# A change to a kernel

A Trainium2 kernel in raw Bass. Each change is traced through the code before it is run; then its result is given, and at the end why.

## The inputs

From the reference program:

~~~python
kernel_name = 'mk_sandwich_d1_jaxref_r8_140a74'
~~~

The reference program's inputs, by name, type and shape:

~~~text
L0_attn_x: float32 [2, 1024, 128]
L0_attn_wq: float32 [128, 1024]
L0_attn_wk_down: float32 [128, 64]
L0_attn_wv_down: float32 [128, 64]
L0_attn_wk_up: float32 [32, 128]
L0_attn_wv_up: float32 [32, 128]
L0_attn_wo: float32 [1024, 128]
L0_ffn_gate_weight: float32 [32, 128]
L0_ffn_gate_bias: float32 [32]
L0_ffn_w_gate: float32 [32, 128, 64]
L0_ffn_w_up: float32 [32, 128, 64]
L0_ffn_w_down: float32 [32, 64, 128]
L0_ffn_shared_w_gate: float32 [128, 64]
L0_ffn_shared_w_up: float32 [128, 64]
L0_ffn_shared_w_down: float32 [64, 128]
L0_ffn_anchor_w_gate: float32 [16, 128, 32]
L0_ffn_anchor_w_up: float32 [16, 128, 32]
L0_ffn_anchor_w_down: float32 [16, 32, 128]
~~~

## The kernel

This version passes the check below. Parts that the changes do not touch are left out, as marked.

~~~python
from contextlib import ExitStack
import concourse.bass as bass
from concourse import mybir
ACT = mybir.ActivationFunctionType
ALU = mybir.AluOpType
AX = mybir.AxisListType
F32 = mybir.dt.float32
F32R = mybir.dt.float32r
BF16 = mybir.dt.bfloat16
U32 = mybir.dt.uint32
P = 128
B, T, D = 2, 1024, 128
HEADS, GROUPS, HD, LAT = 8, 2, 128, 32
REP = HEADS // GROUPS
CH = 512
TPC = CH // P
CPB = T // CH
NCH = B * CPB
NT = B * T // P
SCALE = HD ** -0.5
EPS = 1e-5
QROWS = 3 * LAT
KROWS = QROWS + 3
MASK = -1e30
E, EI = 32, 64
L, LI = 16, 32
SI = 64
EG, ETOP, GTOP = 4, 6, 2
EPG = E // EG
ET, LT = E * EI // P, L * LI // P
MT = ET + LT + 1
WROWS = 3 * E + L
ROUTED_SCALE, ANCHOR_ALPHA = 0.2, 0.1
BIG = 3.0e38
SENTINEL = 3.2e38
BLOCKS = [(b, c, g) for b in range(B) for c in range(CPB) for g in range(GROUPS)]
NB = len(BLOCKS)
SLOTS = 3
KTBUF = 3
EXP_LAG = 1
PV_LAG = 2
QRING = 3
MISC_KINDS = ("xT", "kproj", "vproj", "proj", "shift", "rb", "post_out", "post_T", "post_logits", "post_cwT", "fin_T")
ROUTE_STEPS = 6
QUIET = ("load", "wsplit", "post_add", "fin_add")
TAKES = {"xn_mom": {"ln"}, "post_out": {"ln", "misc"}, "fin_T": {"ln", "misc"}}
GIVES = {"xT": {"ln"}, "post_nrm": {"misc"}, "post_T": {"ln"}, "fin_nrm": {"misc"}, "fin_add": {"ln"}}
def make_timeline():
    line = []
    slots = 0
    held = set()
    agenda = []
    def put(ev):
        line.append(ev)
        held.update(TAKES.get(ev[0], ()))
        held.difference_update(GIVES.get(ev[0], ()))
    def chain(*steps):
        agenda.append([slots + steps[0][0], list(steps)])
    def may(ev):
        needs = set(TAKES.get(ev[0], ()))
        if ev[0] in MISC_KINDS:
            needs.add("misc")
        return not needs & held
    def tick(limit=1):
        for c in list(agenda):
            while c[1] and c[0] <= slots and may(c[1][0][1]):
                ev = c[1][0][1]
                loud = ev[0] not in QUIET
                if loud and limit == 0:
                    break
                limit -= loud
                put(ev)
                c[1].pop(0)
                if c[1]:
                    c[0] = slots + c[1][0][0]
            if not c[1]:
                agenda.remove(c)
    def slot(ev):
        nonlocal slots
        put(ev)
        slots += 1
        if ev[0] == "p1":
            exps.append([slots + EXP_LAG, ev[1:]])
        while exps and exps[0][0] <= slots:
            put(("exp", *exps.pop(0)[1]))
        if ev[0] == "p2" and ev[3] == 1:
            n, kt = ev[1:3]
            steps = [(0, ("pv", n, kt))]
            if kt == block_kts(n) - 1:
                steps.append((2, ("yl", n)))
                if BLOCKS[n][2] == GROUPS - 1:
                    steps += post(n // GROUPS)
            pvs.append([slots + PV_LAG, steps])
        if pvs and pvs[0][0] <= slots:
            steps = pvs.pop(0)[1]
            put(steps[0][1])
            if steps[1:]:
                agenda.insert(0, [slots + steps[1][0], steps[1:]])
        tick()
    def post(m):
        return ([(1, ("post_out", m)), (2, ("post_mom", m)), (2, ("post_nrm", m)), (0, ("post_add", m)), (3, ("post_mom2", m)),
                 (2, ("post_nrm2", m)), (2, ("post_T", m)), (3, ("post_logits", m)), (2, ("route", m, 0))]
                + [(1, ("route", m, r)) for r in range(1, ROUTE_STEPS)] + [(2, ("post_cwT", m))])
    def tokens(c):
        return [(1, ("xn_mom", c)), (2, ("xn_nrm", c)), (2, ("xT", c)), (2, ("kproj", c)), (2, ("vproj", c))]
    pvs = []
    exps = []
    def p1(n):
        width = 1 if BLOCKS[n][1] else 2
        return [("p1", n, i, j, width) for i in range(TPC) for j in range(0, REP, width)]
    for ev in [("xn_mom", 0), ("xn_nrm", 0), ("xT", 0), ("setup_T",), ("kproj", 0), ("setup_am",), ("proj", 0), ("vproj", 0), ("load", 0)]:
        put(ev)
    chain((2, ("proj", 1)))
    chain(*tokens(1))
    for ev in p1(0):
        slot(ev)
    while exps:
        put(("exp", *exps.pop(0)[1]))
    chain((0, ("split", 0)), (1, ("shift", 0)), (1, ("rs", 0)), (1, ("rb", 0)))
    while any(c[1][0][1][0] in ("split", "shift", "rs", "rb") for c in agenda):
        slots += 1
        tick(2)
    for n in range(NB):
        a = [("p2", n, kt, p) for kt in range(block_kts(n)) for p in range(2)]
        b = p1(n + 1) if n + 1 < NB else []
        if n + 2 < NB:
            chain((1, ("proj", n + 2)))
        if n < 2:
            chain(*tokens(n + 2))
        if n in (2, 4):
            which = n // 2 - 1
            chain(*[(2, ("wsplit", which, t)) for t in range(0, MT, 3)], *([(0, ("load", 1))] if which == 0 else []))
        tail = 4 if len(a) == 8 else 6
        lead = len(a) - tail
        done = 0
        for x, ev in enumerate(a):
            want = len(b) if x >= lead else -(-len(b) * (x + 1) // lead)
            while done < want:
                slot(b[done])
                done += 1
                if done == len(b):
                    agenda.insert(0, [slots + 1, [(0, ("split", n + 1)), (1, ("shift", n + 1)), (1, ("rs", n + 1)), (2, ("rb", n + 1))]])
            slot(ev)
    while pvs:
        slots += 1
        steps = pvs.pop(0)[1]
        put(steps[0][1])
        if steps[1:]:
            agenda.insert(0, [slots + steps[1][0], steps[1:]])
    while any(c[1][0][1][0] == "yl" for c in agenda):
        slots += 1
        tick()
    for k in range(NCH * MT + 2):
        if k < NCH * MT:
            put(("gu", k // MT, k % MT))
        if k >= 2:
            m, t = divmod(k - 2, MT)
            put(("down", m, t))
            if t == MT - 1:
                put(("fin_copy", m))
                chain((2, ("fin_T", m)), (3, ("fin_mom", m)), (2, ("fin_nrm", m)), (0, ("fin_add", m)))
        slots += 2
        tick()
    while agenda:
        slots += 1
        tick()
    return line
def block_kts(n):
    return TPC * (BLOCKS[n][1] + 1)
TIMELINE = make_timeline()
SLOT_ORDER = [e for e in TIMELINE if e[0] in ("p1", "p2")]
SLOT = {ev: u for u, ev in enumerate(SLOT_ORDER)}
EXP = {("p1" if ev[0] == "exp" else "p2", *ev[1:]): k for k, ev in enumerate(e for e in TIMELINE if e[0] in ("exp", "p2"))}
P1_LAST = {ev[1]: ev for ev in SLOT_ORDER if ev[0] == "p1"}
MISC = {ev: k for k, ev in enumerate(e for e in TIMELINE if e[0] in MISC_KINDS)}
P1 = {ev: k for k, ev in enumerate(e for e in TIMELINE if e[0] == "p1")}
KT = {ev: k for k, ev in enumerate(e for e in TIMELINE if e[0] == "pv")}
LN = {ev: k for k, ev in enumerate(e for e in TIMELINE if e[0] in ("xn_mom", "post_mom", "post_mom2", "fin_mom"))}
WSPLITS = range(0, MT, 3)
def build(nc, x, wq, wk_down, wv_down, wk_up, wv_up, wo, gate_weight, gate_bias, w_gate, w_up, w_down,
          shared_w_gate, shared_w_up, shared_w_down, anchor_w_gate, anchor_w_up, anchor_w_down, out):
    with ExitStack() as ctx:
        def sb(name, shape, dt=F32):
            return ctx.enter_context(nc.sbuf_tensor(name, shape, dt))
        def sem(name):
            return ctx.enter_context(nc.semaphore(name))
        x_sb = sb("x_sb", [P, NT, D])
        xT_hi = sb("xT_hi", [P, NT * P], F32R)
        xT_lo = sb("xT_lo", [P, NT * P], F32R)
        kst = sb("kst", [P, GROUPS, B * T], F32R)
        qst = sb("qst", [P, QRING, REP, CH], F32R)
        v_sb = sb("v_sb", [P, NT, GROUPS * LAT])
        q_hi = sb("q_hi", [P, CH], F32R)
        q_lo = sb("q_lo", [P, CH], F32R)
        k_hi = sb("k_hi", [GROUPS * LAT, CH], F32R)
        k_lo = sb("k_lo", [GROUPS * LAT, CH], F32R)
        probs = sb("probs", [P, KTBUF, REP, CH])
        ylat = sb("ylat", [P, GROUPS, CH])
        raw = sb("raw", [P, 3 * HEADS * HD])
        w_hi = sb("w_hi", [P, 2, MT, P], F32R)
        w_lo = sb("w_lo", [P, 2, MT, P], F32R)
# ... lines 202 to 206 left out
        smallT = sb("smallT", [P, 3 * E])
        a_s = sb("a_s", [P, HEADS * LAT])
        a_hi = sb("a_hi", [P, HEADS * LAT], F32R)
        a_lo = sb("a_lo", [P, HEADS * LAT], F32R)
        m_sb = sb("m_sb", [P, GROUPS, D])
        gwT_hi = sb("gwT_hi", [P, E], F32R)
        gwT_lo = sb("gwT_lo", [P, E], F32R)
# ... lines 214 to 224 left out
        rsum = sb("rsum", [P, TPC, REP])
        rsum_w = sb("rsum_w", [P, TPC, REP, LAT])
        nm_rest = sb("nm_rest", [P, 2, TPC, REP])
        nm3 = sb("nm3", [P, TPC, 3, REP], BF16)
        shift_rows = sb("shift_rows", [3 * REP, 2, CH], F32R)
        rb = sb("rb", [P, 2, CH])
        stats = sb("stats", [P, TPC, 6])
        mv = sb("mv", [P, TPC, 2])
# ... lines 233 to 254 left out
        cwT = sb("cwT", [WROWS, NCH, CH], BF16)
        moe = probs[:].rearrange("p a j n -> p (a j) n")
        oT = moe[:, 6, :]
        y_out = ylat[:].rearrange("p r (t d) -> p r t d", d=D)
# ... lines 259 to 262 left out
        ps = ctx.enter_context(nc.psum_tensor("ps", [P, 6, CH], F32))
        acc = ctx.enter_context(nc.psum_tensor("acc", [P, CH], F32))
        misc = ctx.enter_context(nc.psum_tensor("misc", [P, CH], F32))
        misc_bf = misc[:].bitcast(BF16)
        def slot(u):
            return ps[:, 2 * (u % SLOTS):2 * (u % SLOTS) + 2, :]
# ... lines 269 to 299 left out
        pv_done = sem("pv_done")
# ... lines 301 to 315 left out
        HILO = {ev: k for k, ev in enumerate(e for e in TIMELINE if e[0] in ("xT", "kproj", "proj", "post_T"))}
# ... lines 317 to 320 left out
        def _(sp):
            def load_inner(experts, anchors, shared):
                sp.dma_start(w_raw[:, 0:ET, :].rearrange("p t (e i) -> p (t e) i", i=EI), experts.rearrange("e d i -> d e i")).then_inc(gu_w_in, 16)
                sp.dma_start(w_raw[:, ET:ET + LT, :].rearrange("p t (e i) -> p (t e) i", i=LI), anchors.rearrange("e d i -> d e i")).then_inc(gu_w_in, 16)
                for r in range(2):
                    sp.dma_start(w_raw[:, MT - 1, SI * r:SI * r + SI], shared).then_inc(gu_w_in, 16)
            for c in range(NCH):
                if c == 1:
                    sp.dma_start(wkv[:, 0:GROUPS * LAT], wk_down).then_inc(kv_w_in, 16)
                    sp.dma_start(wkv[:, GROUPS * LAT:], wv_down).then_inc(kv_w_in, 16)
                    sp.dma_start(small[:, 0, :], wk_up).then_inc(up_w_in, 16)
                    sp.dma_start(small[:, 1, :], wv_up).then_inc(up_w_in, 16)
# ... lines 333 to 340 left out
            for ev in TIMELINE:
# ... lines 342 to 345 left out
                elif ev == ("load", 1):
                    sp.wait_ge(split_done, len(WSPLITS))
                    load_inner(w_up, anchor_w_up, shared_w_up)
                elif kind == "kproj":
                    c = ev[1]
                    sp.wait_ge(lo_ready, HILO[ev] + 1)
                    for g in range(GROUPS):
                        rows = slice(LAT * g, LAT * g + LAT)
                        for r, part in enumerate((k_hi, k_lo, k_hi)):
                            sp.dma_start(kst[LAT * r:LAT * r + LAT, g, CH * c:CH * c + CH].bitcast(F32), part[rows, :].bitcast(F32)).then_inc(k_in[c], 16)
                elif kind == "proj":
                    n = ev[1]
                    sp.wait_ge(lo_ready, HILO[ev] + 1)
                    if n >= QRING:
                        last = n - QRING
                        sp.wait_ge(slot_full, SLOT["p2", last, block_kts(last) - 1, 1] + 1)
                    for r, part in enumerate((q_hi, q_hi, q_lo)):
                        for j in range(REP):
                            sp.dma_start(qst[LAT * r:LAT * r + LAT, n % QRING, j, :].bitcast(F32), part[LAT * j:LAT * j + LAT, :].bitcast(F32)).then_inc(q_in[n % QRING], 16)
                elif kind == "shift":
                    n = ev[1]
# ... lines 367 to 376 left out
        def _(pool):
            links = [0]
            def link(ins):
                links[0] += 1
                ins.then_inc(pool_link, 1)
                pool.wait_ge(pool_link, links[0])
# ... lines 383 to 386 left out
            def rstd_of(ev):
                pool.wait_ge(var_ready, LN[ev] + 1)
                link(nc.gpsimd.tensor_scalar(var_eps[:], mv[:, :, 1], EPS, None, ALU.add))
                nc.gpsimd.tensor_tensor(rstd[:], var_eps[:], half[:].to_broadcast([P, TPC]), ALU.pow).then_inc(rstd_ready, 1)
# ... lines 391 to 413 left out
            nc.gpsimd.iota(anchor_lo[:], pattern=[[E // L, L]], base=0, channel_multiplier=0,
                           allow_small_or_imprecise_dtypes=True).then_inc(consts, 1)
            link(nc.gpsimd.memset(lower[:], 0.0))
            nc.gpsimd.affine_select(out=lower[:], in_=lower[:], compare_op=ALU.is_ge, fill=1.0, base=0,
# ... lines 418 to 420 left out
            nc.gpsimd.tensor_scalar(wd[:, ET:ET + LT, :], wd[:, ET:ET + LT, :], ANCHOR_ALPHA, None, ALU.mult).then_inc(anchors_scaled, 1)
            for ev in TIMELINE:
                kind = ev[0]
                if ev in LN and ev not in (("xn_mom", 0), ("xn_mom", 1)):
                    rstd_of(ev)
                elif kind == "post_add":
# ... lines 427 to 436 left out
                elif kind == "wsplit":
                    _, a, t = ev
                    if t == 0:
                        pool.wait_ge(gu_w_in, 16 * 4 * (a + 1))
                    ts = slice(t, min(MT, t + 3))
                    link(nc.gpsimd.tensor_copy(w_hi[:, a, ts, :], w_raw[:, ts, :]))
                    nc.gpsimd.tensor_tensor(w_lo[:, a, ts, :], w_raw[:, ts, :], w_hi[:, a, ts, :].bitcast(F32), ALU.subtract).then_inc(split_done, 1)
        CONSTS = 10
        @block.scalar
        def _(act):
            def evacuate_hi(ev, dst, src):
                act.wait_ge(misc_full, MISC[ev] + 1)
                nc.scalar.activation(dst, src, ACT.Copy).then_inc(hi_ready, 1)
            for ev in TIMELINE:
                kind = ev[0]
                if kind == "setup_T":
                    act.wait_ge(wT_full, 2)
                    nc.scalar.activation(wqT, ps[:, 0:2, :].rearrange("p a (h d) -> p (a h) d", d=D), ACT.Copy).then_inc(wqT_ready, 1)
                elif kind in ("xT", "post_T"):
                    c = ev[1]
                    evacuate_hi(ev, xT_hi[:, CH * c:CH * c + CH], misc[:])
                elif kind == "kproj":
                    c = ev[1]
                    if c >= 1:
                        act.wait_ge(k_in[c - 1], 16 * 3 * GROUPS)
                    evacuate_hi(ev, k_hi[:], misc[0:GROUPS * LAT, :])
                elif kind == "proj":
                    n = ev[1]
                    if n >= 1:
                        act.wait_ge(q_in[(n - 1) % QRING], 16 * 3 * REP * ((n - 1) // QRING + 1))
                    evacuate_hi(ev, q_hi[:], misc[:])
                elif kind == "exp":
                    _, n, i, j, width = ev
                    p1 = ("p1", *ev[1:])
                    keys = CH * BLOCKS[n][1] + P * (i + 1)
                    act.wait_ge(nmax_ready, P1[p1] + 1)
                    for r in range(width):
                        scores = slot(SLOT[p1]).rearrange("p a n -> p (a n)")[:, CH * r:CH * r + keys]
                        last = nc.scalar.activation(scores, scores, ACT.Exp, bias=nmax[:, n % 2, i, j + r:j + r + 1],
                                                    accum_out=sums[:, n % 2, i, j + r:j + r + 1])
                    last.then_inc(slot_free, 1)
                elif kind == "p2":
                    _, n, kt, p = ev
                    u = SLOT[ev]
                    off = P * max(0, kt - TPC * BLOCKS[n][1])
                    k = KT["pv", n, kt]
                    act.wait_ge(slot_full, u + 1)
                    if k >= KTBUF:
                        act.wait_ge(pv_done, k - KTBUF + 1)
                    nc.scalar.activation(probs[:, k % KTBUF, 2 * p:2 * p + 2, off:CH], slot(u)[:, :, 0:CH - off], ACT.Exp).then_inc(slot_free, 1)
                elif kind == "post_logits":
                    act.wait_ge(misc_full, MISC[ev] + 1)
                    nc.scalar.activation(enx[:].rearrange("p t e -> p (t e)"), misc[:, 0:TPC * E], ACT.Exp, scale=-1.0).then_inc(logits_read, 1)
                elif kind == "gu":
                    _, m, t = ev
                    k = MT * m + t
                    rows = SI if t == MT - 1 else P
                    act.wait_ge(gu_full, k + 1)
                    if k == 0:
                        act.wait_ge(pv_done, len(KT))
                    nc.scalar.activation(moe[0:rows, k % 2, :], ps[0:rows, 3 * (k % 2), :], ACT.Silu).then_inc(silu_ready, 1)
                elif kind == "fin_copy":
                    m = ev[1]
                    act.wait_ge(down_done, MT * (m + 1))
                    if m >= 1:
                        act.wait_ge(misc_full, MISC["fin_T", m - 1] + 1)
                    nc.scalar.activation(oT, acc[:], ACT.Copy).then_inc(oT_ready, 1)
        @block.vector
        def _(dve):
            links = [0]
            def link(ins):
                links[0] += 1
                ins.then_inc(vec_link, 1)
                dve.wait_ge(vec_link, links[0])
            def moments(src):
                for t in range(TPC):
                    last = nc.vector.bn_stats(stats[:, t, :], src[:, t, :])
                link(last)
                for t in range(TPC):
                    last = nc.vector.bn_aggr(mv[:, t, :], stats[:, t, :])
                last.then_inc(var_ready, 1)
            def normalise(ev, mom, src):
                k = NORMED[ev]
                dve.wait_ge(rstd_ready, LN[mom] + 1)
                if k:
# ... lines 522 to 526 left out
                    elif before == "post_nrm2":
                        dve.wait_ge(misc_full, MISC["post_T", m] + 1)
                    else:
                        dve.wait_ge(y_ready, m + 1)
                for t in range(TPC):
# ... lines 532 to 534 left out
            def evacuate_lo(ev, dst, src, hi):
                dve.wait_ge(misc_full, MISC[ev] + 1)
                dve.wait_ge(hi_ready, HILO[ev] + 1)
                nc.vector.tensor_tensor(dst, src, hi.bitcast(F32), ALU.subtract).then_inc(lo_ready, 1)
            def halves(dst_hi, dst_lo, src):
                link(nc.vector.tensor_copy(dst_hi, src))
                return nc.vector.tensor_tensor(dst_lo, src, dst_hi.bitcast(F32), ALU.subtract)
            for ev in TIMELINE:
# ... lines 543 to 556 left out
                elif kind == "setup_am":
                    dve.wait_ge(small_ready, 1)
                    link(halves(gwT_hi[:], gwT_lo[:], smallT[:, 2 * E:3 * E]))
                    dve.wait_ge(am_full, 1)
                    link(nc.vector.tensor_scalar(a_s[:], ps[:, 3, 0:HEADS * LAT], SCALE, None, ALU.mult))
                    link(halves(a_hi[:], a_lo[:], a_s[:]))
                    dve.wait_ge(am_full, 2)
                    nc.vector.tensor_copy(m_sb[:].rearrange("p g d -> p (g d)"), ps[:, 4, 0:GROUPS * D]).then_inc(setup_done, 1)
                elif kind == "xT":
                    c = ev[1]
                    evacuate_lo(ev, xT_lo[:, CH * c:CH * c + CH], misc[:], xT_hi[:, CH * c:CH * c + CH])
                elif kind == "kproj":
                    c = ev[1]
                    evacuate_lo(ev, k_lo[:], misc[0:GROUPS * LAT, :], k_hi[:])
                elif kind == "proj":
                    n = ev[1]
                    evacuate_lo(ev, q_lo[:], misc[:], q_hi[:])
                elif kind == "vproj":
                    c = ev[1]
                    dve.wait_ge(misc_full, MISC[ev] + 1)
                    nc.vector.tensor_copy(v_sb[:, TPC * c:TPC * c + TPC, :].rearrange("p t l -> p (t l)"),
                                          misc[:, 0:TPC * GROUPS * LAT]).then_inc(misc_free, 1)
                elif kind == "p1":
                    _, n, i, j, width = ev
                    u = SLOT[ev]
                    keys = CH * BLOCKS[n][1] + P * (i + 1)
                    dve.wait_ge(slot_full, u + 1)
                    if width == 1:
                        scores = slot(u).rearrange("p a n -> p (a n)")[:, 0:keys]
                    else:
                        scores = slot(u)[:, :, 0:keys]
                    nc.vector.tensor_reduce(nmax[:, n % 2, i, j:j + width], scores, AX.X, ALU.max, negate=True).then_inc(nmax_ready, 1)
                elif kind == "split":
                    n = ev[1]
                    dve.wait_ge(nmax_ready, P1[P1_LAST[n]] + 1)
                    if n >= 1:
                        dve.wait_ge(misc_full, MISC["shift", n - 1] + 1)
                    left = nmax[:, n % 2]
                    for part in range(3):
# ... lines 596 to 600 left out
                        link(nc.vector.tensor_tensor(nm_rest[:, part], left, nm3[:, :, part, :], ALU.subtract))
                        left = nm_rest[:, part]
                elif kind == "shift":
                    n = ev[1]
                    dve.wait_ge(misc_full, MISC[ev] + 1)
                    if n >= 2:
                        dve.wait_ge(shift_in[(n - 2) % QRING], 48 * ((n - 2) // QRING + 1))
                    nc.vector.tensor_copy(shift_rows[:, n % 2, :], misc[0:3 * REP, :]).then_inc(shift_ready, 1)
                elif kind == "rs":
                    n = ev[1]
                    dve.wait_ge(slot_free, EXP[P1_LAST[n]] + 1)
                    link(nc.vector.reciprocal(rsum[:], sums[:, n % 2]))
                    if n >= 1:
                        dve.wait_ge(misc_full, MISC["rb", n - 1] + 1)
                    nc.vector.tensor_copy(rsum_w[:], rsum[:].unsqueeze(3).to_broadcast([P, TPC, REP, LAT])).then_inc(rsum_ready, 1)
                elif kind == "rb":
                    n = ev[1]
                    dve.wait_ge(misc_full, MISC[ev] + 1)
                    if n >= 2:
                        dve.wait_ge(ylat_ready, n - 1)
                    nc.vector.tensor_copy(rb[:, n % 2, :], misc[:]).then_inc(misc_free, 1)
                elif kind == "yl":
                    n = ev[1]
                    b, c, g = BLOCKS[n]
                    dve.wait_ge(pv_done, KT["pv", n, block_kts(n) - 1] + 1)
                    dve.wait_ge(misc_free, FREED["rb", n] + 1)
                    if n >= GROUPS:
                        dve.wait_ge(misc_full, MISC["post_out", n // GROUPS - 1] + 1)
                    nc.vector.tensor_tensor(ylat[:, g, :], acc[:], rb[:, n % 2, :], ALU.mult).then_inc(ylat_ready, 1)
                elif kind == "post_mom":
                    m = ev[1]
                    dve.wait_ge(misc_full, MISC["post_out", m] + 1)
                    moments(misc[:].rearrange("p (t d) -> p t d", d=D))
                elif kind == "post_nrm":
                    m = ev[1]
                    normalise(ev, ("post_mom", m), misc[:].rearrange("p (t d) -> p t d", d=D))
                elif kind == "post_mom2":
                    m = ev[1]
                    dve.wait_ge(resid_ready, m + 1)
                    moments(x_sb[:, TPC * m:TPC * m + TPC, :])
                elif kind == "post_nrm2":
                    m = ev[1]
                    normalise(ev, ("post_mom2", m), x_sb[:, TPC * m:TPC * m + TPC, :])
                elif kind == "post_T":
                    m = ev[1]
                    evacuate_lo(ev, xT_lo[:, CH * m:CH * m + CH], misc[:], xT_hi[:, CH * m:CH * m + CH])
                elif kind == "route":
                    _, m, step = ev
                    if step == 0:
# ... lines 650 to 711 left out
                elif kind == "gu":
                    _, m, t = ev
                    k = MT * m + t
                    rows = SI if t == MT - 1 else P
                    bank = 3 * (k % 2)
                    dve.wait_ge(silu_ready, k + 1)
                    if k >= 2:
                        dve.wait_ge(down_done, k - 1)
                    if t == MT - 1:
                        nc.vector.tensor_tensor(moe[0:rows, 4 + k % 2, :], moe[0:rows, k % 2, :], ps[0:rows, bank + 1, :], ALU.mult).then_inc(h_ready, 1)
                    else:
                        link(nc.vector.tensor_tensor(moe[:, 2 + k % 2, :], moe[:, k % 2, :], ps[:, bank + 1, :], ALU.mult))
                        nc.vector.tensor_tensor(moe[:, 4 + k % 2, :], moe[:, 2 + k % 2, :], ps[:, bank + 2, :], ALU.mult).then_inc(h_ready, 1)
# ... lines 725 to 728 left out
                elif kind == "fin_nrm":
                    m = ev[1]
                    normalise(ev, ("fin_mom", m), misc[:].rearrange("p (t d) -> p t d", d=D))
        @block.tensor
        def _(pe):
            def misc_turn(ev):
# ... lines 735 to 746 left out
                elif before[0] in ("post_out", "fin_T"):
                    pe.wait_ge(normed_ready, NORMED[before[0].replace("out", "nrm").replace("T", "nrm"), before[1]] + 1)
                else:
                    pe.wait_ge(misc_free, FREED[before] + 1)
            def three(dst, lhs, rhs):
                nc.tensor.matmul(dst, lhs[0], rhs[0], start=True, stop=False)
                nc.tensor.matmul(dst, lhs[0], rhs[1], start=False, stop=False)
                return nc.tensor.matmul(dst, lhs[1], rhs[0], start=False, stop=True)
            for ev in TIMELINE:
                kind = ev[0]
                if kind == "setup_T":
                    pe.wait_ge(up_w_in, 16 * 3)
                    for r in range(3):
                        last = nc.tensor.transpose(ps[:, 2, E * r:E * r + E], small[:, r, :], ident[0:E, 0:E])
                    last.then_inc(wT_full, 1)
                    pe.wait_ge(attn_w_in, 16 * 2)
                    for h in range(HEADS):
                        last = nc.tensor.transpose(ps[:, h // 4, D * (h % 4):D * (h % 4) + D], wq_sb[:, HD * h:HD * h + HD], ident[:])
                    last.then_inc(wT_full, 1)
                elif kind == "setup_am":
                    pe.wait_ge(wqT_ready, 1)
                    pe.wait_ge(small_ready, 1)
                    for h in range(HEADS):
                        last = nc.tensor.matmul(ps[:, 3, LAT * h:LAT * h + LAT], wqT[:, h, :], smallT[:, 0:LAT], start=True, stop=True)
                    last.then_inc(am_full, 1)
                    for h in range(HEADS):
                        g, j = h // REP, h % REP
                        last = nc.tensor.matmul(ps[LAT * j:LAT * j + LAT, 4, D * g:D * g + D], smallT[:, E:E + LAT], wo_sb[:, h, :], start=True, stop=True)
                    last.then_inc(am_full, 1)
                elif kind in ("xT", "post_T"):
                    if kind == "xT" and ev[1] == 0:
                        pe.wait_ge(consts, 1)
                    pe.wait_ge(normed_ready, NORMED["xn_nrm" if kind == "xT" else "post_nrm2", ev[1]] + 1)
                    misc_turn(ev)
                    for t in range(TPC):
                        last = nc.tensor.transpose(misc[:, P * t:P * t + P], normed[:, t, :], ident[:])
                    last.then_inc(misc_full, 1)
                elif kind == "kproj":
                    c = ev[1]
                    cols = slice(CH * c, CH * c + CH)
                    misc_turn(ev)
                    if c == 0:
                        pe.wait_ge(wkv_ready, 1)
                    pe.wait_ge(lo_ready, HILO["xT", c] + 1)
                    three(misc[:], (wkv_hi[:], wkv_lo[:]), (xT_hi[:, cols], xT_lo[:, cols])).then_inc(misc_full, 1)
                elif kind == "vproj":
                    c = ev[1]
                    misc_turn(ev)
                    wv = slice(GROUPS * LAT, 2 * GROUPS * LAT)
                    for t in range(TPC):
                        cols = slice(CH * c + P * t, CH * c + P * t + P)
                        last = three(misc[:, GROUPS * LAT * t:GROUPS * LAT * (t + 1)], (xT_hi[:, cols], xT_lo[:, cols]), (wkv_hi[:, wv], wkv_lo[:, wv]))
                    last.then_inc(misc_full, 1)
                elif kind == "proj":
                    n = ev[1]
                    b, c, g = BLOCKS[n]
                    m = CPB * b + c
                    cols = slice(CH * m, CH * m + CH)
                    heads = slice(REP * LAT * g, REP * LAT * (g + 1))
                    misc_turn(ev)
                    if n == 0:
                        pe.wait_ge(setup_done, 1)
                    pe.wait_ge(lo_ready, HILO["xT", m] + 1)
                    three(misc[:], (a_hi[:, heads], a_lo[:, heads]), (xT_hi[:, cols], xT_lo[:, cols])).then_inc(misc_full, 1)
                elif kind == "p1":
                    _, n, i, j, width = ev
                    b, c, g = BLOCKS[n]
                    u = SLOT[ev]
                    keys = CH * c + P * (i + 1)
                    if (i, j) == (0, 0):
                        pe.wait_ge(q_in[n % QRING], 16 * 3 * REP * (n // QRING + 1))
                        for cc in range(c + 1):
                            pe.wait_ge(k_in[CPB * b + cc], 16 * 3 * GROUPS)
                        pe.wait_ge(consts, 6)
                    if u >= SLOTS:
                        pe.wait_ge(slot_free, EXP[SLOT_ORDER[u - SLOTS]] + 1)
                    for r in range(width):
                        lhs = qst[0:QROWS, n % QRING, j + r, P * i:P * i + P]
                        for h in range(c + 1):
                            cols = min(CH, keys - CH * h)
                            at = T * b + CH * h
                            nc.tensor.matmul(slot(u)[:, r + h, 0:cols], lhs, kst[0:QROWS, g, at:at + cols], start=True, stop=(h < c))
                        last = nc.tensor.matmul(slot(u)[:, r + c, P * i:P * i + P], ident_bf[:], mask1[:], start=False, stop=True)
                    last.then_inc(slot_full, 1)
                elif kind == "shift":
                    n = ev[1]
                    misc_turn(ev)
                    pe.wait_ge(nm3_ready, n + 1)
                    for i in range(TPC):
                        last = nc.tensor.matmul(misc[0:3 * REP, P * i:P * i + P], nm3[:, i].rearrange("p a j -> p (a j)"), ident_bf[:], start=True, stop=True)
                    last.then_inc(misc_full, 1)
                elif kind == "rb":
                    n = ev[1]
                    misc_turn(ev)
                    pe.wait_ge(rsum_ready, n + 1)
                    for i in range(TPC):
                        last = nc.tensor.transpose(misc[:, P * i:P * i + P], rsum_w[:, i].rearrange("p j l -> p (j l)"), ident[:])
                    last.then_inc(misc_full, 1)
                elif kind == "p2":
                    _, n, kt, p = ev
                    b, c, g = BLOCKS[n]
                    u = SLOT[ev]
                    diag = kt >= TPC * c
                    off = P * max(0, kt - TPC * c)
                    if (kt, p) == (0, 0):
                        pe.wait_ge(shift_in[n % QRING], 48 * (n // QRING + 1))
                    pe.wait_ge(slot_free, EXP[SLOT_ORDER[u - SLOTS]] + 1)
                    at = T * b + P * kt
                    for r in range(2):
                        j = 2 * p + r
                        last = nc.tensor.matmul(slot(u)[:, r, 0:CH - off], kst[0:KROWS, g, at:at + P], qst[0:KROWS, n % QRING, j, off:CH], start=True, stop=not diag)
                        if diag:
                            last = nc.tensor.matmul(slot(u)[:, r, 0:P], ident_bf[:], mask2[:], start=False, stop=True)
                    last.then_inc(slot_full, 1)
                elif kind == "pv":
                    _, n, kt = ev
                    b, c, g = BLOCKS[n]
                    k = KT[ev]
                    off = P * max(0, kt - TPC * c)
                    pe.wait_ge(slot_free, EXP["p2", n, kt, 1] + 1)
                    if kt == 0 and n >= 1:
                        pe.wait_ge(ylat_ready, n)
                    if kt == 0:
                        for cc in range(c + 1):
                            pe.wait_ge(misc_free, FREED["vproj", CPB * b + cc] + 1)
                    for j in range(REP):
                        last = nc.tensor.matmul(acc[LAT * j:LAT * j + LAT, off:CH], v_sb[:, (T // P) * b + kt, LAT * g:LAT * g + LAT], probs[:, k % KTBUF, j, off:CH],
                                                start=(kt == 0), stop=(kt == block_kts(n) - 1))
                    last.then_inc(pv_done, 1)
                elif kind == "post_out":
                    m = ev[1]
                    misc_turn(ev)
                    pe.wait_ge(ylat_ready, GROUPS * (m + 1))
                    for t in range(TPC):
                        for g in range(GROUPS):
                            last = nc.tensor.matmul(misc[:, D * t:D * t + D], ylat[:, g, P * t:P * t + P], m_sb[:, g, :], start=(g == 0), stop=(g == GROUPS - 1))
                    last.then_inc(misc_full, 1)
                elif kind == "post_logits":
                    m = ev[1]
                    misc_turn(ev)
                    pe.wait_ge(lo_ready, HILO["post_T", m] + 1)
                    for t in range(TPC):
                        cols = slice(CH * m + P * t, CH * m + P * t + P)
                        last = three(misc[:, E * t:E * t + E], (xT_hi[:, cols], xT_lo[:, cols]), (gwT_hi[:], gwT_lo[:]))
                    last.then_inc(misc_full, 1)
                elif kind == "post_cwT":
                    m = ev[1]
                    misc_turn(ev)
                    pe.wait_ge(weights_ready, m + 1)
                    for t in range(TPC):
                        last = nc.tensor.transpose(misc_bf[0:WROWS, P * t:P * t + P], weights[:, t, :], ident_bf[:])
                    last.then_inc(misc_full, 1)
                elif kind == "gu":
                    _, m, t = ev
                    k = MT * m + t
                    bank = 3 * (k % 2)
                    cols = slice(CH * m, CH * m + CH)
                    if k == 0:
                        pe.wait_ge(split_done, 2 * len(WSPLITS))
                        pe.wait_ge(slot_free, len(SLOT))
                    if t == 0:
                        pe.wait_ge(cwT_ready, m + 1)
# ... lines 909 to 911 left out
                    for a in range(2):
                        last = three(ps[:, bank + a, :], (w_hi[:, a, t, :], w_lo[:, a, t, :]), (xT_hi[:, cols], xT_lo[:, cols]))
                    if t < MT - 1:
                        last = nc.tensor.matmul(ps[:, bank + 2, :], sel[:, t, :], cwT[:, m, :], start=True, stop=True)
                    last.then_inc(gu_full, 1)
                elif kind == "down":
                    _, m, t = ev
                    k = MT * m + t
                    rows = SI if t == MT - 1 else P
                    pe.wait_ge(h_ready, k + 1)
                    if k == 0:
                        pe.wait_ge(anchors_scaled, 1)
                        pe.wait_ge(ylat_ready, NB)
                    if t == 0 and m >= 1:
                        pe.wait_ge(oT_ready, m)
                    nc.tensor.matmul(acc[:], wd[0:rows, t, :], moe[0:rows, 4 + k % 2, :], start=(t == 0), stop=(t == MT - 1)).then_inc(down_done, 1)
                elif kind == "fin_T":
                    m = ev[1]
                    misc_turn(ev)
                    pe.wait_ge(oT_ready, m + 1)
                    for t in range(TPC):
                        last = nc.tensor.transpose(misc[:, P * t:P * t + P], oT[:, P * t:P * t + P], ident[:])
                    last.then_inc(misc_full, 1)
MISC_ORDER = sorted(MISC, key=MISC.get)
FREED = {ev: k for k, ev in enumerate(e for e in MISC_ORDER if e[0] in ("vproj", "rb"))}
NORMED_ORDER = [e for e in TIMELINE if e[0] in ("xn_nrm", "post_nrm", "post_nrm2", "fin_nrm")]
NORMED = {ev: k for k, ev in enumerate(NORMED_ORDER)}
_NAMES = ["attn_x", "attn_wq", "attn_wk_down", "attn_wv_down", "attn_wk_up", "attn_wv_up", "attn_wo", "ffn_gate_weight", "ffn_gate_bias",
          "ffn_w_gate", "ffn_w_up", "ffn_w_down", "ffn_shared_w_gate", "ffn_shared_w_up", "ffn_shared_w_down", "ffn_anchor_w_gate",
          "ffn_anchor_w_up", "ffn_anchor_w_down"]
def kernel(**inputs):
# ... lines 943 to 947 left out
    for name in _NAMES:
        a = np.ascontiguousarray(inputs[f"L0_{name}"])
        arrays[f"in_{name}"] = a
        args.append(nc.dram_tensor(f"in_{name}", a.shape, mybir.dt.from_np(a.dtype), kind="ExternalInput").ap())
    args.append(nc.dram_tensor("result", (B, T, D), F32, kind="ExternalOutput").ap())
# ... lines 953 to 956 left out
~~~

## The check

Each version is built for the chip and then run in the instruction-level simulator with its race detector on. The run must end, and the outputs must be finite and agree with the reference within bounds. A version can fail by a data race, a semaphore race, a deadlock, NaN or inf, wrong values, a read of memory that it has not written, or a refusal by the build. The simulator fills memory that was never written with NaN and refuses most reads of bytes that still belong to an earlier tile.

## Change 1, to the kernel above

~~~diff
--- before.py
+++ after.py
@@ -39,6 +39,7 @@
 KTBUF = 3
 EXP_LAG = 1
 PV_LAG = 2
+YL_LAG = 1
 QRING = 3
 MISC_KINDS = ("xT", "kproj", "vproj", "proj", "shift", "rb", "post_out", "post_T", "post_logits", "post_cwT", "fin_T")
 ROUTE_STEPS = 6
@@ -61,12 +62,12 @@
         if ev[0] in MISC_KINDS:
             needs.add("misc")
         return not needs & held
-    def tick(limit=1):
+    def tick(limit=1, tensor=True):
         for c in list(agenda):
             while c[1] and c[0] <= slots and may(c[1][0][1]):
                 ev = c[1][0][1]
                 loud = ev[0] not in QUIET
-                if loud and limit == 0:
+                if loud and (limit == 0 or (ev[0] in MISC_KINDS and not tensor)):
                     break
                 limit -= loud
                 put(ev)
@@ -75,6 +76,15 @@
                     c[0] = slots + c[1][0][0]
             if not c[1]:
                 agenda.remove(c)
+    def product():
+        ev = pvs.pop(0)[1]
+        put(ev)
+        n, kt, h = ev[1:]
+        if (kt, h) == (block_kts(n) - 1, 1):
+            steps = [(YL_LAG, ("yl", n))]
+            if BLOCKS[n][2] == GROUPS - 1:
+                steps += post(n // GROUPS)
+            agenda.insert(0, [slots + steps[0][0], steps])
     def slot(ev):
         nonlocal slots
         put(ev)
@@ -84,19 +94,11 @@
         while exps and exps[0][0] <= slots:
             put(("exp", *exps.pop(0)[1]))
         if ev[0] == "p2" and ev[3] == 1:
-            n, kt = ev[1:3]
-            steps = [(0, ("pv", n, kt))]
-            if kt == block_kts(n) - 1:
-                steps.append((2, ("yl", n)))
-                if BLOCKS[n][2] == GROUPS - 1:
-                    steps += post(n // GROUPS)
-            pvs.append([slots + PV_LAG, steps])
-        if pvs and pvs[0][0] <= slots:
-            steps = pvs.pop(0)[1]
-            put(steps[0][1])
-            if steps[1:]:
-                agenda.insert(0, [slots + steps[1][0], steps[1:]])
-        tick()
+            pvs.extend([slots + PV_LAG + h, ("pv", ev[1], ev[2], h)] for h in range(2))
+        due = bool(pvs) and pvs[0][0] <= slots
+        if due:
+            product()
+        tick(1, not due)
     def post(m):
         return ([(1, ("post_out", m)), (2, ("post_mom", m)), (2, ("post_nrm", m)), (0, ("post_add", m)), (3, ("post_mom2", m)),
                  (2, ("post_nrm2", m)), (2, ("post_T", m)), (3, ("post_logits", m)), (2, ("route", m, 0))]
@@ -143,10 +145,7 @@
             slot(ev)
     while pvs:
         slots += 1
-        steps = pvs.pop(0)[1]
-        put(steps[0][1])
-        if steps[1:]:
-            agenda.insert(0, [slots + steps[1][0], steps[1:]])
+        product()
     while any(c[1][0][1][0] == "yl" for c in agenda):
         slots += 1
         tick()
@@ -174,7 +173,7 @@
 P1_LAST = {ev[1]: ev for ev in SLOT_ORDER if ev[0] == "p1"}
 MISC = {ev: k for k, ev in enumerate(e for e in TIMELINE if e[0] in MISC_KINDS)}
 P1 = {ev: k for k, ev in enumerate(e for e in TIMELINE if e[0] == "p1")}
-KT = {ev: k for k, ev in enumerate(e for e in TIMELINE if e[0] == "pv")}
+PV = {ev: k for k, ev in enumerate(e for e in TIMELINE if e[0] == "pv")}
 LN = {ev: k for k, ev in enumerate(e for e in TIMELINE if e[0] in ("xn_mom", "post_mom", "post_mom2", "fin_mom"))}
 WSPLITS = range(0, MT, 3)
 def build(nc, x, wq, wk_down, wv_down, wk_up, wv_up, wo, gate_weight, gate_bias, w_gate, w_up, w_down,
@@ -479,10 +478,10 @@
                     _, n, kt, p = ev
                     u = SLOT[ev]
                     off = P * max(0, kt - TPC * BLOCKS[n][1])
-                    k = KT["pv", n, kt]
+                    k = PV["pv", n, kt, 0] // 2
                     act.wait_ge(slot_full, u + 1)
                     if k >= KTBUF:
-                        act.wait_ge(pv_done, k - KTBUF + 1)
+                        act.wait_ge(pv_done, 2 * (k - KTBUF + 1))
                     nc.scalar.activation(probs[:, k % KTBUF, 2 * p:2 * p + 2, off:CH], slot(u)[:, :, 0:CH - off], ACT.Exp).then_inc(slot_free, 1)
                 elif kind == "post_logits":
                     act.wait_ge(misc_full, MISC[ev] + 1)
@@ -493,7 +492,7 @@
                     rows = SI if t == MT - 1 else P
                     act.wait_ge(gu_full, k + 1)
                     if k == 0:
-                        act.wait_ge(pv_done, len(KT))
+                        act.wait_ge(pv_done, len(PV))
                     nc.scalar.activation(moe[0:rows, k % 2, :], ps[0:rows, 3 * (k % 2), :], ACT.Silu).then_inc(silu_ready, 1)
                 elif kind == "fin_copy":
                     m = ev[1]
@@ -622,7 +621,7 @@
                 elif kind == "yl":
                     n = ev[1]
                     b, c, g = BLOCKS[n]
-                    dve.wait_ge(pv_done, KT["pv", n, block_kts(n) - 1] + 1)
+                    dve.wait_ge(pv_done, PV["pv", n, block_kts(n) - 1, 1] + 1)
                     dve.wait_ge(misc_free, FREED["rb", n] + 1)
                     if n >= GROUPS:
                         dve.wait_ge(misc_full, MISC["post_out", n // GROUPS - 1] + 1)
@@ -859,19 +858,21 @@
                             last = nc.tensor.matmul(slot(u)[:, r, 0:P], ident_bf[:], mask2[:], start=False, stop=True)
                     last.then_inc(slot_full, 1)
                 elif kind == "pv":
-                    _, n, kt = ev
+                    _, n, kt, h = ev
                     b, c, g = BLOCKS[n]
-                    k = KT[ev]
+                    k = PV[ev] // 2
                     off = P * max(0, kt - TPC * c)
+                    half_cols = (CH - off) // 2
+                    cols = slice(off + half_cols * h, off + half_cols * (h + 1))
                     pe.wait_ge(slot_free, EXP["p2", n, kt, 1] + 1)
-                    if kt == 0 and n >= 1:
+                    if kt == 0 and h == 0 and n >= 1:
                         pe.wait_ge(ylat_ready, n)
                     if kt == 0:
                         for cc in range(c + 1):
                             pe.wait_ge(misc_free, FREED["vproj", CPB * b + cc] + 1)
                     for j in range(REP):
-                        last = nc.tensor.matmul(acc[LAT * j:LAT * j + LAT, off:CH], v_sb[:, (T // P) * b + kt, LAT * g:LAT * g + LAT], probs[:, k % KTBUF, j, off:CH],
-                                                start=(kt == 0), stop=(kt == block_kts(n) - 1))
+                        last = nc.tensor.matmul(acc[LAT * j:LAT * j + LAT, cols], v_sb[:, (T // P) * b + kt, LAT * g:LAT * g + LAT], probs[:, k % KTBUF, j, cols],
+                                                start=(kt == 0 and h == 0), stop=(kt == block_kts(n) - 1 and h == 1))
                     last.then_inc(pv_done, 1)
                 elif kind == "post_out":
                     m = ev[1]
~~~

### Trace

1. Hunks in order.
 - `YL_LAG = 1` is new.
 - `tick(limit, tensor)`: an event of `MISC_KINDS` breaks out when `tensor` is False.
 - `product()` puts one half product. After the last half it inserts `yl` (plus `post`) at the front of the agenda.
 - `slot()`: each `p2` with p=1 queues two `pv` entries at `slots + 2 + h`; a due slot calls `product()` and then `tick(1, False)`.
 - The drain `while pvs` calls `product()` only.
 - `KT` becomes `PV`, with twice the entries.
 - ACT `p2` and `gu` thresholds on `pv_done` change; so does DVE `yl`.
 - PE `pv`: column halves of `acc`, `start` only at kt=0, h=0, and `stop` at the last half.

2. Column halves. At kt=0, `off`=0, so h=0 writes 0:256 and h=1 writes 256:512. At the last kt, off=384, giving 384:448 and 448:512. Widths 256, 192, 128 and 64 per half cover every column once.

3. Does h=1 at kt=0, with start False, add onto the previous block's numbers? The Trainium skill (PSUM) says a `first_mm` matmul clears the bits over the whole 2 KiB bank in the quadrants it writes. Head j writes its own quadrant, rows 32j. Its h=0 matmul therefore clears columns 256:512 too, and h=1 finds clear bits and overwrites. Later kt add. Each quadrant gets its own start in the j loop of h=0. Closed by `start=(kt == 0 and h == 0)`.

4. Counts. Products leave `pvs` in order (kt,0),(kt,1), so `PV[...,0]` is even and `//2` is the old k. ACT reusing a `probs` buffer waits for `2 * (k - KTBUF + 1)`: k=3 waits 2, both halves of product 0. `len(PV)` = 2·48 = 96 matches the final count. `yl` waits on the h=1 index + 1. The `ylat_ready` wait at h=0 also covers h=1, since it sits in front of it on PE. All close.

5. The timeline decides the rest, since every engine walks it in order. Which slots are due? The start: `p1(0)` takes 8 slots and the first chains run to slot 12; count block 0 from 0 there. Block 0 has 8 `p2`, 8 `p1`, lead 4, tail 4: p=1 slots at counts 6, 12, 14, 16, so due counts are 8,9 and 14..19. `split(1)` goes at 12 and `shift(1)` at 13 (not due), `rs(1)` at 14. `rb(1)` is ripe at 16 and blocked through 19; `yl(0)` takes 20, `rb(1)` takes 21. `yl(1)` comes much later, so this order is fine.

6. Do tokens and projections come too late? `proj(2)` at 1, `xT(2)` at 6, `kproj(2)` at 10, `vproj(2)` at 22, `proj(3)` at 23, `xT(3)` at 24, `kproj(3)` at 26, `vproj(3)` at 30. `p1(4)` begins at 73, and `proj(4)` lands near 51. No trouble here.

7. Middle trip, block 1 into 2. Block 1 ends at 40, with due slots 38..43; `shift(2)` at 37. `rb(2)` is ripe at 40, blocked to 43; `yl(1)` takes 44 and `post_out(0)` 45, which holds misc until `post_nrm` at 49. `rb(2)` goes at 50, before `yl(2)` at 76. Block 2 has 16 `p2` and 16 `p1`, lead 10: p=1 slots at 46, 51, 56, 61, 66, 68, 70, 72. `shift(3)` at 67 is free; `rb(3)` is blocked 70..75, `yl(2)` takes 76, `rb(3)` 77. In block 3 `shift(4)` is ripe at 90, which is due, and goes at 91, still before `p2(4)` at 99. These blocks pass because the following `p1` slots leave free slots.

8. The last block has no such `p1` slots. Block 6 starts at 136 and repeats block 2: `split(7)` at 162, `shift(7)` at 163, `rs(7)` at 164, `rb(7)` ripe at 166. Block 6 p=1 slots at 162, 164, 166, 168 make 164..171 due. For n=7, `b = p1(n + 1) if n + 1 < NB else []` is empty, so its 16 `p2` run at 169..184 back to back. Their p=1 slots 170, 172, ..., 184 make 172..187 due. So every count from 164 to 187 is due.

9. Could `rb(7)` be put in any of them? Each of these slots calls `tick(1, not due)`, that is tensor False, and `rb` is in `MISC_KINDS`, so `(ev[0] in MISC_KINDS and not tensor)` breaks. Counts 185..187 run in `while pvs`, which never calls `tick`. So `rb(7)` is still on the agenda when the last half is put at 187.

10. What happens at 188? `product()` did `agenda.insert(0, ...)` with `yl(7)` ripe at 188. The loop `while any(... == "yl" ...)` runs `tick()` with limit 1. It scans the front chain first: `("yl", 7)` is loud, is put, and limit becomes 0. The `rb(7)` chain behind it then meets `limit == 0` and breaks. The timeline has `yl(7)` before `rb(7)`.

11. On DVE, `yl(7)` waits `dve.wait_ge(misc_free, FREED["rb", n] + 1)`. `FREED` has 4 `vproj` and 8 `rb`; `rb(7)` is last, index 11, so the threshold is 12. The increments printed for `misc_free` are DVE's own `vproj` and `rb` copies: 4 + 7 = 11 before `yl(7)`. The twelfth follows in the same DVE stream, behind the wait. It can never arrive. `misc_turn` is partly left out, but it waits on PE and cannot supply it.

12. Does something earlier fail? `yl(6)` is put at 172, right after `pv(7,0,0)`, which waits for `ylat_ready` 7. No DVE event between them needs a later PE event, and `rb(6)` went at about 146. `acc` keeps its ordering through `ylat_ready` and `pv_done`; no unordered access was found.

13. Weighing. The split product itself is sound in bits, counts and buffers. The schedule starves `rb(7)` for the whole last block and puts it after the `yl(7)` that needs it. That is fixed by the Python timeline, so it holds on every schedule. DVE is expected to stop at `misc_free` 11 of 12, with PE stuck behind it at `post_out(3)` waiting for `ylat_ready` 8: a deadlock.

Verdict before the run: it deadlocks (chance of passing: 3 in 100).

### Result

The version deadlocked.

~~~text
DeadlockException: Deadlock detected!
simulate(): machine quiescent with 64 timeline(s) still parked — deadlock:
  core 0 I-1003: parked on SemWait { wait: SyncWait { sync_type: semaphore, id: 148, ant_name: Some("gu_full"), wait_mode: sem_ge_imm, wait_value: Some(2), wait_reg: None }, receive_overhead_ns: 8 }
  core 0 I-2083: parked on SemWait { wait: SyncWait { sync_type: semaphore, id: 122, ant_name: Some("misc_free"), wait_mode: sem_ge_imm, wait_value: Some(12), wait_reg: None }, receive_overhead_ns: 11 }
  core 0 I-247: parked on SemWait { wait: SyncWait { sync_type: semaphore, id: 153, ant_name: Some("y_ready"), wait_mode: sem_ge_imm, wait_value: Some(1), wait_reg: None }, receive_overhead_ns: 0 }
[cut]
~~~

## Trying a fix

Steps 8 to 11 found it: I-2083 is the Vector engine at `yl(7)`, waiting for `misc_free` 12. The `gu_full` 2 and `y_ready` 1 waits follow from it. The drain must run ticks, so that `rb(7)` precedes the last product and `yl(7)`.

~~~diff
--- before.py
+++ after.py
@@ -147,4 +147,5 @@
         slots += 1
         product()
+        tick()
     while any(c[1][0][1][0] == "yl" for c in agenda):
         slots += 1
~~~

At count 185 the drain's tick puts `rb(7)`, whose chain stands before the one holding `post_cwT(2)`; that one can follow at 186. The last product at 187 queues `yl(7)` for 188, so the twelfth `misc_free` increment precedes its wait. Earlier blocks keep their order. The remaining risk is the later `post_cwT(2)`, whose `misc_turn` lines are partly left out, and a fault behind the deadlock; both look small. Chance of passing: 90 in 100.

The patched version passed the check.

The run confirms that `rb(7)` now comes before `yl(7)` and that the later `post_cwT(2)` breaks nothing in the check; the patched version was not run on a chip. The patch cures the fault. It gives up a small part of the change: in counts 185..187 a misc event may again share a count with a half product. Tying `y_ready` 1 to the fault rests on left-out lines.

## Why change 1 failed

The deciding rule is in the code: a wait placed ahead of its only remaining increment in one engine's stream is never met. Before the change the `tick()` in every slot, still limited to one loud event, barred no misc event for a product, and this kept `rb(n)` ahead of `yl(n)`. A chip would hang too; the Trainium skill on debugging hangs lists unsatisfiable waits as a usual cause (not run there).

The trace in hindsight. The forecast before the run was right, and steps 8 to 11 decided it. Recounted: block lengths 16, 24, 32, 24, 16, 24, 32 and 16 slots; the 48 key tiles and 96 products; and the `rb` places at 21, 50, 77 and 146. That `misc_turn` cannot supply the increment rested partly on left-out lines, though every printed `misc_free` increment is DVE's. The patched version keeps the column halves and their counts, and its pass supports steps 2 to 4.

To carry over. When a generated schedule starts to bar a class of events from some slots, walk the last block, where the filler slots are gone. Check that each producer is still placed before the event on the same engine that waits for it.
